# A change to a kernel

A Trainium2 kernel in raw Bass. Each change is traced through the code before it is run; then its result is given, and at the end why.

## The inputs

From the reference program:

~~~python
kernel_name = 'mk_gnn_ffn_d2_gnn_r8_c04f3a'
~~~

The reference program's inputs, by name, type and shape:

~~~text
x: float32 [1250, 768]
src: int32 [20000]
dst: int32 [20000]
L0_gnn_W0: float32 [768, 768]
L0_gnn_al0: float32 [12, 64]
L0_gnn_ar0: float32 [12, 64]
L0_gnn_b0: float32 [768]
L0_gnn_W1: float32 [768, 768]
L0_gnn_al1: float32 [12, 64]
L0_gnn_ar1: float32 [12, 64]
L0_gnn_b1: float32 [768]
L0_gnn_W2: float32 [768, 768]
L0_gnn_al2: float32 [1, 768]
L0_gnn_ar2: float32 [1, 768]
L0_gnn_b2: float32 [768]
L0_ffn_router_w: float32 [8, 768]
L0_ffn_w1: float32 [8, 256, 768]
L0_ffn_w2: float32 [8, 768, 256]
L1_gnn_W1: float32 [768, 2048]
L1_gnn_a1_src: float32 [4, 512]
L1_gnn_a1_dst: float32 [4, 512]
L1_gnn_b1: float32 [2048]
L1_gnn_W2: float32 [2048, 768]
L1_gnn_a2_src: float32 [1, 768]
L1_gnn_a2_dst: float32 [1, 768]
L1_gnn_b2: float32 [768]
L1_ffn_Wg: float32 [768, 8]
L1_ffn_W1: float32 [8, 768, 384]
L1_ffn_b1: float32 [8, 384]
L1_ffn_W2: float32 [8, 384, 768]
L1_ffn_b2: float32 [8, 768]
~~~

## The kernel

This version passes the check below. Parts that the changes do not touch are left out, as marked.

~~~python
from contextlib import ExitStack
import numpy as np
import concourse.bass as bass
from concourse import mybir
F32 = mybir.dt.float32
BF16 = mybir.dt.bfloat16
I16 = mybir.dt.int16
I32 = mybir.dt.int32
ALU = mybir.AluOpType
ACT = mybir.ActivationFunctionType
AX = mybir.AxisListType
N = 1250
P = 125
T = N // P
HALF = N // 2
HT = T // 2
E = 20000
EP = 125
PER = 4
GROUPS = E // (PER * EP)
C = 768
CK = C // 128
EX = 8
NONE = -1.0e30
TINY = 1.0e-30
EPS = 1e-5
RING = 4
YG = 3
SLOPE = 0.2
ST = 128
MAX_TILES = (2 * N) // ST + EX
MIN_TILES = -(-2 * N // ST)
# ... lines 33 to 42 stand in the diff
        w = -(-(total - at) // (parts - n))
        w += w % 2 if at + w < total else 0
        out.append((at, w))
        at += w
    return out
class Step:
    def __init__(self, eng, sem):
        self.eng, self.sem, self.base, self.k = eng, sem, 0, 0
    def add(self, instruction):
        instruction.then_inc(self.sem, 1)
        self.k += 1
    def wait(self):
        self.eng.wait_ge(self.sem, self.base + self.k)
    def enter(self, i, per_round):
        self.kept = self.base + self.k
        self.base, self.k, self.per = self.kept + i * per_round, 0, per_round
    def leave(self, rounds):
        assert self.k == self.per, (self.k, self.per)
        self.base, self.k = self.kept + rounds * self.per, 0
class Gat:
    def __init__(self, name, heads, width, k_tiles, prep, spill, add_z, signals, before):
        self.inner = before if before is not None and before.batched else None
        self.name, self.H, self.D, self.KT = name, heads, width, k_tiles
        self.F = heads * width
        self.K = k_tiles * 128
        self.prep, self.spill, self.add_z = prep, spill, add_z
        self.batched = width == 64
        self.groups = [(g, min(4, k_tiles - g)) for g in range(0, k_tiles, 4)]
        if spill:
            self.chunks = [(h * width, width) for h in range(heads)]
            self.ring = 2
        else:
            self.chunks = [(0, self.F // 2), (self.F // 2, self.F // 2)]
            self.ring = 4 if self.batched else 2
        self.cols = [(0, width + 1)] if self.batched else [(0, width // 2), (width // 2, width // 2 + 1)]
        bias = prep == "elu"
        self.vectors = 48 if bias else 32
        G, NC, of = len(self.groups), len(self.chunks), [(heads + 1) // 2, heads // 2]
        banks = 2 * heads if self.batched else T * heads
        own = not self.batched
        laid = heads - own
        of_dma = [n - own * (u == 0) for u, n in enumerate(of)]
        told = 0 if heads == 1 else 1
        self.totals = dict(
            w_in=[16] * 2, v_in=self.vectors, scored=T, x_in=[16 * HT * (not spill and self.inner is None)] * 2, x_free=T, half_prep=T, mid=T, prepped=T, tp_ready=G * T, xt_ready=G * T,
# ... lines 88 to 95 stand in the diff
        if before is not None:
            for k in self.totals:
                had, more = before.since[k], before.totals[k]
                self.since[k] = [x + y for x, y in zip(had, more)] if isinstance(had, list) else had + more
        self.el_spread = signals["el_spread"]
        self.r_first = signals["r_first"]
        self.r_spread = signals["r_spread"]
        self.row1_sb = signals["row1_sb"]
        self.row2_sb = signals["row2_sb"]
        self.w_in = signals["w_in"]
        self.v_in = signals["v_in"]
        self.scored = signals["scored"]
        self.scaled = signals["scaled"]
        self.relued = signals["relued"]
        self.t_ready = signals["t_ready"]
        self.added = signals["added"]
        self.rb2_in = signals["rb2_in"]
        self.er_in = signals["er_in"]
        self.r2_in = signals["r2_in"]
        self.x_in = signals["x_in"]
        self.x_free = signals["x_free"]
        self.half_prep = signals["half_prep"]
        self.mid = signals["mid"]
        self.prepped = signals["prepped"]
        self.tp_ready = signals["tp_ready"]
        self.xt_ready = signals["xt_ready"]
        self.zp_ready = signals["zp_ready"]
        self.z_ready = signals["z_ready"]
        self.ones = signals["ones"]
        self.spilled = signals["spilled"]
        self.elt_ready = signals["elt_ready"]
        self.elt_sb = signals["elt_sb"]
        self.el_out = signals["el_out"]
# ... lines 129 to 132 left out
        self.r_out = signals["r_out"]
        self.rb_in = signals["rb_in"]
# ... lines 135 to 142 left out
class Moe:
    def __init__(self, name, inner, balanced, bias, sem):
        self.name, self.I, self.IC, self.balanced, self.bias = name, inner, inner // 128, balanced, bias
# ... lines 146 to 178 left out
            self.b2_in = s("b2_in")
            self.gt_ready = s("gt_ready")
            self.gt_sb = s("gt_sb")
            self.gb_ready = s("gb_ready")
            self.gb_free = s("gb_free")
        self.y_done = s("y_done")
        self.stored = s("stored")
def graph_transformer(nc, A, out):
    ctx = ExitStack()
    with ctx:
        sems = []
        def sem(name):
            s = ctx.enter_context(nc.semaphore(name))
            sems.append(s)
            return s
        def sb(name, shape, dt=F32):
            return ctx.enter_context(nc.sbuf_tensor(name, shape, dt))
        AT = sb("edge_counts", [P, T, N], I16)
        MB = sb("no_edge_bias", [P, T, N], BF16)
        ident = sb("ident", [128, 128])
        noti = sb("not_ident", [P, P], BF16)
        elr = sb("elr", [P, T * 24])
        el2 = sb("el2", [P, T * 12])
        el8 = sb("el8", [P, T * 12])
        spread = sb("spread", [P + 1, P])
        small = sb("small", [128, 256])
        ARENA = 38400
        arena = sb("arena", [128, ARENA])
        def carve(at, parts, width):
            assert at + width <= ARENA, (at, width)
            return arena[0:parts, at:at + width]
        P_AT, P_W = 0, 12500
# ... lines 211 to 216 stand in the diff
        MADE_AT = KEPT_AT + 304
        YG_AT = MADE_AT + 2 * 2048
        assert YG_AT + YG * 2 * C + CK * 2 * P + 384 <= ACC_AT
        Ph = [carve(P_AT + h * T * HALF, P, T * HALF).rearrange("p (s d) -> p s d", s=T) for h in range(2)]
        psum = ctx.enter_context(nc.psum_tensor("psum", [128, 8 * 512], F32))
        banks = [psum[:, i * 512:(i + 1) * 512] for i in range(8)]
        def dram(name, shape, dt=F32):
            return nc.dram_tensor(name, shape, dt, kind="Internal").ap()
        el_rows = dram("el_rows", (24, N))
        r_rows = dram("r_rows", (12, 2 * T, P))
        z_heads = dram("z_heads", (4, N, 512))
        raw3 = dram("raw3", (N, 2048))
        x2 = dram("x2", (N, C))
        xn_rows = dram("xn_rows", (N, C))
        y_rows = dram("y_rows", (MAX_TILES * ST, C))
        by_tile = lambda a: a.rearrange("(t p) f -> p t f", p=P)
        over = lambda row, parts=P: row.partition_broadcast(parts)
        signals = dict(
            w_in=[sem("w_in0"), sem("w_in1")],
            v_in=sem("v_in"),
            el_spread=sem("el_spread"),
            r_first=sem("r_first"),
            r_spread=sem("r_spread"),
            row1_sb=sem("row1_sb"),
            row2_sb=sem("row2_sb"),
            scaled=sem("scaled"),
            scored=sem("scored"),
            relued=sem("relued"),
            t_ready=sem("t_ready"),
            added=sem("added"),
            rb2_in=[sem("rb2_in0"), sem("rb2_in1")],
            er_in=[sem("er_in0"), sem("er_in1")],
# ... lines 249 to 267 left out
            r_out=[sem("r_out0"), sem("r_out1")],
            rb_in=[sem("rb_in0"), sem("rb_in1")],
            z_in=[sem("z_in0"), sem("z_in1")],
            e_ready=sem("e_ready"),
            leaned=sem("leaned"),
            p_ready=sem("p_ready"),
            p_free=sem("p_free"),
            ag_ready=sem("ag_ready"),
            out_done=sem("out_done"),
            stored=[sem("stored0"), sem("stored1")],
        )
        layers = []
        for args in [
            ("g0", 12, 64, CK, "ln", False, True),
            ("g1", 12, 64, CK, "elu", False, True),
            ("g2", 1, C, CK, "elu", False, True),
            ("g3", 4, 512, CK, "ln", True, False),
            ("g4", 1, C, 16, "elu", False, False),
        ]:
            layers.append(Gat(*args, signals, layers[-1] if layers else None))
        moes = [Moe("m0", 256, True, False, sem), Moe("m1", 384, False, True, sem)]
        for n, L in enumerate(layers):
            L.W, L.al, L.ar = [(A["L0_gnn_W0"], A["L0_gnn_al0"], A["L0_gnn_ar0"]),
                               (A["L0_gnn_W1"], A["L0_gnn_al1"], A["L0_gnn_ar1"]),
                               (A["L0_gnn_W2"], A["L0_gnn_al2"], A["L0_gnn_ar2"]),
                               (A["L1_gnn_W1"], A["L1_gnn_a1_src"], A["L1_gnn_a1_dst"]),
                               (A["L1_gnn_W2"], A["L1_gnn_a2_src"], A["L1_gnn_a2_dst"])][n]
            L.src = [A["x"], None, None, None, raw3][n]
            L.src_bias = [None, A["L0_gnn_b0"], A["L0_gnn_b1"], None, A["L1_gnn_b1"]][n]
            L.dst = raw3
            L.w_sb = carve(P_AT, 128, L.KT * L.F).rearrange("p (k f) -> p k f", k=L.KT)
            at = S_AT
            if L.spill:
# ... lines 301 to 312 stand in the diff
            if L.batched:
# ... lines 314 to 322 stand in the diff
            if L.batched:
                L.erb = [carve(at + u * N, P, N) for u in range(2)]
                at += 2 * N
                L.r2 = [carve(at + half * 3 * HALF, P + 1, 3 * HALF).rearrange("p (u d) -> p u d", u=3) for half in range(2)]
                at += 6 * HALF
                L.ex = [carve(at + u * HALF, P, HALF) for u in range(4)]
                L.elt = carve(at, 24, N)
# ... lines 330 to 335 stand in the diff
                L.e = [carve(at + u * HALF, P, HALF) for u in range(2)]
                at += 2 * HALF
                L.m = [carve(at + u * HALF, P, HALF) for u in range(2)]
                at += 2 * HALF
            if L.H > 1:
                L.junk = carve(at, P, HALF).bitcast(BF16)
                at += HALF
                width = HT * 64 if L.batched else L.D
                L.og = [carve(at + u * width, P, width) for u in range(2)]
                at += 2 * width
                L.rt = [carve(at + u * P, 2 * T, P) for u in range(2)]
                at += 2 * P
            else:
                assert at <= ACC_AT
            if L.spill:
                L.elt = carve(at, 24, N)
            if L.batched:
                L.z = carve(Z_AT, P, T * L.H * 65).rearrange("p (t h f) -> p t h f", t=T, h=L.H)
                L.z_ones = L.z[:, :, :, 64:65]
            elif L.spill:
                L.zh = [carve(Z_AT + u * T * 513, P, T * 513).rearrange("p (t f) -> p t f", t=T) for u in range(2)]
                held = (L.H - 1) * L.D
                L.stage = [carve(ACC_AT + u * held, P, held).rearrange("p (h f) -> p h f", h=L.H - 1) for u in range(2)]
            else:
                L.z = carve(Z_AT, P, T * (C + 1)).rearrange("p (t f) -> p t f", t=T)
                L.z_ones = L.z[:, :, C:C + 1]
            L.elr = elr[:, 0:T * 2 * L.H].rearrange("p (t h) -> p t h", t=T)
            L.el2 = el2[:, 0:T * L.H].rearrange("p (t h) -> p t h", t=T)
            L.el8 = el8[:, 0:T * L.H].rearrange("p (t h) -> p t h", t=T)
        for n, M in enumerate(moes):
            M.res, M.raw_bias = [(A["x"], A["L0_gnn_b2"]), (x2, A["L1_gnn_b2"])][n]
            layers[2 + 2 * n].moe = M
            M.dst = [x2, out][n]
# ... lines 369 to 382 left out
            assert at <= Z_AT and xt_late + 2 * CK * P <= P_AT + T * HALF
# ... lines 384 to 391 left out
            assert Z_END + 3 * C + P + ST <= S_AT
# ... lines 393 to 410 left out
            M.rows = carve(at + LIST, ST, 1).bitcast(I32)
            at += LIST + 1
            M.onesq = carve(at, P, P)
            assert at + P <= MADE_AT
            at = MADE_AT
# ... lines 416 to 431 left out
            M.in_row = carve(Z_AT, P, 2 * T * ST).rearrange("p (s k) -> p s k", s=2 * T)
            M.yg = [[carve(YG_AT + (2 * v + k) * C, P, C) for k in range(2)] for v in range(YG)]
        G0 = S_AT
        iota = carve(G0, P, N // 2).bitcast(I16)
        at = G0 + HALF
# ... lines 437 to 453 left out
        oh_s = [carve(at + u * HALF, EP, N // 2).bitcast(BF16) for u in range(PER)]
        at += PER * HALF
# ... lines 456 to 459 left out
        a_blk = [carve(at + u * N, P, N) for u in range(2)]
        cuts = split(N, 3)
        CUT = (HALF + 1) // 2
# ... lines 463 to 474 left out
        def graph_sync(e):
            e.dma_start(ident[:, :], A["ident"]).then_inc(gs["in"], 16)
            e.dma_start(iota, over(A["nodes"])).then_inc(gs["in"], 16)
# ... lines 478 to 481 left out
        def load_projection(e, L, part):
            rows = slice(part * L.KT // 2, (part + 1) * L.KT // 2)
            e.dma_start(L.w_sb[:, rows, :], L.W.rearrange("(k p) f -> p k f", p=128)[:, rows, :]).then_inc(L.w_in[part], 16)
        def load_vectors(e, L):
            for u, r in enumerate((L.al, L.ar)):
                e.dma_start(L.al_b[u].rearrange("p h d -> p (h d)"), over(r.rearrange("h d -> (h d)"))).then_inc(L.v_in, 16)
            if L.src_bias is not None:
                e.dma_start(L.xbias, over(L.src_bias)).then_inc(L.v_in, 16)
        def load_residual(e, L, M):
            e.wait_ge(L.r_ready, L.since["r_ready"] + 1)
            e.dma_start(M.wr, M.router.rearrange("(k p) e -> p k e", p=128)).then_inc(M.c_in, 16)
            e.dma_start(M.rbias, over(M.raw_bias)).then_inc(M.c_in, 16)
            e.dma_start(M.lanes, over(A["lanes"])).then_inc(M.c_in, 16)
            e.dma_start(M.order, over(A["order"])).then_inc(M.c_in, 16)
            e.dma_start(M.steps, over(A["steps"])).then_inc(M.c_in, 16)
            e.dma_start(M.node, A["node_ids"]).then_inc(M.c_in, 16)
            e.dma_start(M.before, A["before"]).then_inc(M.c_in, 16)
            if M.bias:
                e.dma_start(M.b1, A["L1_b1"]).then_inc(M.c_in, 16)
            with e.Fori(0, HT) as i:
                for u in range(2):
                    t = 2 * i + u
                    e.wait_ge(L.out_done, L.since["out_done"] + t + 1)
                    e.dma_start(M.rawt[u], by_tile(M.res)[:, t, :]).then_inc(M.x_in[u], 16)
        def gat_sync(e, L):
            if not L.spill:
                load_vectors(e, L)
            if not L.spill and L.inner is None:
                with e.Fori(0, HT) as i:
                    for u in range(2):
                        t = 2 * i + u
                        e.wait_ge(L.x_free, L.since["x_free"] + t + 1)
                        e.dma_start(L.xin[u], by_tile(L.src)[:, t, :]).then_inc(L.x_in[u], 16)
            if L.H == 1:
                load_residual(e, L, L.moe)
                return
            e.wait_ge(L.elt_sb, L.since["elt_sb"] + 3)
            e.dma_start(el_rows[0:2 * L.H, :], L.elt[0:2 * L.H, :]).then_inc(L.el_out, 16)
            e.wait_ge(L.el_out, L.since["el_out"] + 16)
            def load_el(h, u):
                e.dma_start(L.elb[u], over(el_rows[h, :])).then_inc(L.elb_in[u], 16)
            def load_er(h, u):
                e.dma_start(L.erb[u], over(el_rows[h + L.H, :])).then_inc(L.er_in[u], 16)
# ... lines 525 to 537 stand in the diff
                        apart(e)
                    for v in range(3):
                        e.dma_start(L.r2[half][P:P + 1, v, :],
                                    r_rows[h, T + half * HT:T + (half + 1) * HT, :].rearrange("(o t) p -> o (t p)", o=1)
                                    ).then_inc(L.r2_in[half], 16)
                    if half == 0 and more:
                        load_el(h + 2, u)
            def move_r(h, u, i):
                e.wait_ge(L.rt_sb, L.since["rt_sb"] + h)
                e.dma_start(r_rows[h, :, :], L.rt[u]).then_inc(L.r_out[u], 16)
                e.wait_ge(L.r_out[u], L.since["r_out"][u] + 16 * (i + u))
                apart(e)
                e.dma_start(L.rb[u], over(r_rows[h, :, :].rearrange("(r t) p -> r (t p)", r=2))).then_inc(L.rb_in[u], 16)
            def load_z(h, u):
                e.dma_start(L.zh[u][:, :, 0:L.D], by_tile(z_heads[h, :, :])).then_inc(L.z_in[u], 16)
            if L.batched:
                load_el(0, 0)
            load_el(1, 1)
            if L.batched:
                load_er(0, 0)
                load_er(1, 1)
# ... lines 559 to 565 stand in the diff
                with e.Fori(1, L.H // 2 - 1) as i:
                    for u in range(2):
                        rows_of(2 * i + u, u, i, True)
                for u in range(2):
                    rows_of(L.H - 2 + u, u, L.H // 2 - 1, False)
                return
            if L.spill:
                for u in range(2):
                    e.wait_ge(L.spilled[u], L.since["spilled"][u] + 16 * HT)
                e.wait_ge(L.ones, L.since["ones"] + 1)
            load_z(1, 1)
            move_r(1, 1, 0)
            with e.Fori(1, L.H // 2) as i:
                for u in range(2):
                    h = 2 * i + u
                    e.wait_ge(L.r_ready, L.since["r_ready"] + h - 1)
                    load_el(h, u)
                    e.wait_ge(L.p_free, L.since["p_free"] + 2 * h)
                    load_z(h, u)
                    e.wait_ge(L.e_ready, L.since["e_ready"] + 2 + 2 * T * (h - 1))
                    apart(e)
                    move_r(h, u, i)
        def span(e, M, x):
            return (e.value_load(M.span[0:1, bass.ds(x, 1)], min_val=0, max_val=MAX_TILES),
                    e.value_load(M.span[0:1, bass.ds(x + EX, 1)], min_val=0, max_val=MAX_TILES))
        def all_tiles(e, M):
            return e.value_load(M.span[0:1, 2 * EX - 1:2 * EX], min_val=1, max_val=MAX_TILES)
        def moe_sync(e, M, following):
            def load_w(x, u):
                e.dma_start(M.w1s[u], M.w1[x, :, :].rearrange("(k p) i -> p k i", p=128)).then_inc(M.w_in[u], 16)
                e.dma_start(M.w2s[u], M.w2[x, :, :].rearrange("(k p) f -> p k f", p=128)).then_inc(M.w_in[u], 16)
            e.wait_ge(y_clear, 16 * (MAX_TILES - MIN_TILES))
            load_w(0, 0)
# ... lines 599 to 615 left out
            if following is not None:
# ... lines 617 to 621 left out
            if following is not None:
# ... lines 623 to 643 left out
        def gat_to_gat(e, L, following):
            e.wait_ge(L.p_free, L.since["p_free"] + 2 + 2 * L.H - 1)
            load_projection(e, following, 0)
            if following.KT * following.F > T * HALF:
                p_is_free(e, L)
            load_projection(e, following, 1)
            if following.inner is None:
# ... lines 651 to 668 left out
        def gat_gpsimd(e, L):
            def store(h):
                for half in range(2):
                    for d in range(HT):
                        j = half * HT + d
                        e.wait_ge(L.out_done, L.since["out_done"] + 2 + T * h + j + 1)
                        e.dma_start(by_tile(L.dst)[:, j, bass.ds(h * L.D, L.D)],
                                    L.og[j % 2][:, 0:L.D]).then_inc(L.stored[j % 2], 16)
            if L.spill:
                with e.Fori(0, L.H) as h:
                    store(h)
        def moe_gpsimd(e, M):
# ... lines 681 to 685 left out
            at = bass.IndirectOffsetOnAxis(ap=M.rows, axis=0)
            e.tensor_copy(M.rows, M.list[:, 0:1]).then_inc(M.rows_ready, 1)
# ... lines 688 to 690 left out
            with e.Fori(0, n) as g:
                e.wait_ge(M.xg_in, 16 * g + 16)
                apart(e)
                e.tensor_copy(M.rows, M.list[:, bass.ds(g + 1, 1)]).then_inc(M.rows_ready, 1)
# ... lines 695 to 700 left out
            for t in range(T):
                if t >= YG:
                    e.wait_ge(M.y_done, t - YG + 1)
                for k in range(2):
                    at = bass.IndirectOffsetOnAxis(ap=M.slot_i[:, k * T + t:k * T + t + 1], axis=0)
# ... lines 706 to 782 left out
        def block_exponents(j):
            mid = (5 + 2 * (j % 2)) * 512
            return psum[0:P, mid - CUT:mid - CUT + HALF]
        def gat_tensor(e, L):
            G, NC = len(L.groups), len(L.chunks)
# ... lines 788 to 833 left out
            if L.batched:
# ... lines 835 to 849 left out
                    e.wait_ge(L.z_ready, L.since["z_ready"] + RING + NC * T)
                if g == 2:
                    e.wait_ge(L.elt_sb, L.since["elt_sb"] + 1)
                for t in range(4 * g, min(T, 4 * g + 4)):
                    ins = e.transpose(banks[g % 2][0:2 * L.H, (t % 4) * P:(t % 4 + 1) * P], L.elr[:, t, :], ident[0:P, 0:P])
                ins.then_inc(L.elt_ready, 1)
            def turn_r(h, u):
                e.wait_ge(L.r_ready, L.since["r_ready"] + h + 1)
                before = h if L.batched else h - 1
                if not isinstance(before, int) or before > 0:
                    e.wait_ge(L.rt_sb, L.since["rt_sb"] + before)
                e.transpose(banks[0][0:2 * T, 0:P], small[0:P, 64 + u * 2 * T:64 + (u + 1) * 2 * T], ident[0:P, 0:P]).then_inc(L.rt_ready, 1)
            def aggregate(h, u, i, last):
                if L.spill and not (isinstance(h, int) and h == 0):
                    e.wait_ge(L.z_in[u], L.since["z_in"][u] + 16 * (i + u))
                for half in range(2):
                    for d in range(HT):
                        j = half * HT + d
                        e.wait_ge(L.out_done, L.since["out_done"] + T * h + j + 1)
                        for c, (at, w) in enumerate(L.cols):
                            for s in range(T):
                                if d == 0 and c == 0:
                                    e.wait_ge(L.p_ready, L.since["p_ready"] + 4 + 2 * T * h + half * T + s + 1)
                                ins = e.matmul(banks[2 + 2 * (j % 2) + c][0:P, 0:w], Ph[half][:, s, d * P:(d + 1) * P],
                                               (L.zh[u] if L.spill else L.z)[:, s, at:at + w], start=(s == 0), stop=(s == T - 1))
                        ins.then_inc(L.ag_ready, 1)
                        if j == 1 and not last:
                            turn_r(h + 1, 1 - u)
                        if L.H == 1:
                            for t in NODES_AT.get(j, []):
                                turn_nodes(e, L.moe, t)
                    e.matmul(banks[6][0:1, 0:1], ident[:, 0:1], ident[:, 0:1], start=True, stop=True).then_inc(L.p_free, 1)
            def exponents(h, j):
# ... lines 883 to 889 stand in the diff
                    ins = e.matmul(o[:, at:to], spread[:, :], L.r2[half][:, s % 3, at:to], start=True, stop=True)
                ins.then_inc(L.t_ready, 1)
            def sum_tile(h, half, d, part):
                if d == 0 and part == 0:
                    e.wait_ge(L.out_done, L.since["out_done"] + 2 * h + half + 1)
                if d == 0:
                    e.wait_ge(L.p_ready, L.since["p_ready"] + 4 + 2 * T * h + half * T + (part + 1) * HT)
                for s in range(part * HT, (part + 1) * HT):
                    ins = e.matmul(banks[2 + half][0:P, d * 65:(d + 1) * 65], Ph[half][:, s, d * P:(d + 1) * P], L.z[:, s, h, :],
                                   start=(s == 0), stop=(s == T - 1))
                if d == HT - 1 and part == 1:
                    ins.then_inc(L.ag_ready, 1)
                    e.matmul(banks[1][0:1, 0:1], ident[:, 0:1], ident[:, 0:1], start=True, stop=True).then_inc(L.p_free, 1)
            def batched_head(h, u, first, last):
                for j in range(2 * T):
                    half, s = j // T, j % T
                    if s not in ADD_AT:
                        exponents(h, j)
                    if not (first and half == 0):
                        sum_tile(h if half else h - 1, 1 - half, s // 2, s % 2)
                    if j == TURN_EARLY and not last:
                        turn_r(h + 1, 1 - u)
            if L.batched:
                turn_r(0, 0)
                batched_head(0, 0, True, False)
                batched_head(1, 1, False, False)
                with e.Fori(1, L.H // 2 - 1) as i:
                    for u in range(2):
                        batched_head(2 * i + u, u, False, False)
                batched_head(L.H - 2, 0, False, False)
                batched_head(L.H - 1, 1, False, True)
                for d in range(HT):
# ... lines 922 to 1045 left out
        def gat_scalar(e, L):
            G, NC = len(L.groups), len(L.chunks)
            if L is layers[0]:
# ... lines 1049 to 1062 left out
            def keep(t, u, i):
                for c, (at, w) in enumerate(L.chunks):
                    bank = banks[2 + (u * NC + c) % L.ring]
                    e.wait_ge(L.zp_ready, L.since["zp_ready"] + NC * t + c + 1)
                    if L.spill and c == 1:
                        e.wait_ge(L.scored, L.since["scored"] + t + 1)
                    if L.spill and c == 1 and isinstance(i, int) and i == 0:
# ... lines 1070 to 1072 left out
                    if L.spill and c == 1 and not (isinstance(i, int) and i == 0):
                        e.wait_ge(L.spilled[u], L.since["spilled"][u] + 16 * i)
                    apart(e)
                    if L.batched:
                        o = L.z[:, t, at // 64:(at + w) // 64, 0:64]
                        s = bank[0:P, 0:w].rearrange("p (h f) -> p h f", f=64)
                    elif L.spill:
# ... lines 1080 to 1084 left out
                if L.spill:
# ... lines 1086 to 1097 left out
            if L.spill:
                around(0)
            with e.Fori(1 if L.spill else 0, HT - 1) as i:
# ... lines 1101 to 1104 left out
            if L.spill:
                e.wait_ge(moes[0].stored, 16 * T)
            for g in range(3 if L.H > 1 else 0):
                n = min(4, T - 4 * g)
                e.wait_ge(L.elt_ready, L.since["elt_ready"] + g + 1)
                e.activation(L.elt[0:2 * L.H, 4 * g * P:(4 * g + n) * P], banks[g % 2][0:2 * L.H, 0:n * P], ACT.Copy).then_inc(L.elt_sb, 1)
            if L.batched:
                e.wait_ge(L.el_out, L.since["el_out"] + 16)
            e.wait_ge(L.scaled, L.since["scaled"] + 1)
            if L.spill:
                for u in range(2):
                    e.wait_ge(L.spilled[u], L.since["spilled"][u] + 16 * HT)
            def copy_row1(half):
                e.wait_ge(L.r_spread, L.since["r_spread"] + half + 1)
                at = half * HALF
                e.activation(L.rb[0][:, 0, at:at + 4 * P], banks[0][0:P, 0:4 * P], ACT.Copy)
                e.activation(L.rb[0][:, 0, at + 4 * P:at + HALF], banks[4 + 2 * half][0:P, 0:P], ACT.Copy).then_inc(L.row1_sb, 1)
            def first_exps():
                copy_row1(0)
                exps(0, 0, 0, range(2))
                copy_row1(1)
                exps(0, 0, 0, range(2, ROWS_AT))
                if L.H > 1:
                    rows(1, 1)
                exps(0, 0, 0, range(ROWS_AT, 2 * T))
            def rows(h, u):
                e.wait_ge(L.rt_ready, L.since["rt_ready"] + h + L.batched)
                e.activation(L.rt[u], banks[0][0:2 * T, 0:P], ACT.Copy).then_inc(L.rt_sb, 1)
            def exps(h, u, i, js):
                for j in js:
                    half, s = j // T, j % T
                    e.wait_ge(L.leaned, L.since["leaned"] + 2 * T * h + j + 1)
                    e.wait_ge(L.p_ready, L.since["p_ready"] + 2 * T * h + j + 3)
                    apart(e)
# ... lines 1139 to 1144 stand in the diff
                e.activation(L.r2[half][0:P, s % 3, :], L.erb[u][:, half * HALF:(half + 1) * HALF], ACT.Relu,
                             bias=L.el8[:, s, bass.ds(h, 1)], scale=1.0 - SLOPE).then_inc(L.relued, 1)
            def exponentials(h, j):
                half, s = j // T, j % T
                if s in ADD_AT:
                    e.wait_ge(L.added, L.since["added"] + ADDS * h + of_vector(j) + 1)
                    src = L.ex[j % 4]
                else:
                    e.wait_ge(L.t_ready, L.since["t_ready"] + TURNS * h + j - of_vector(j) + 1)
                    src = block_exponents(j)
                e.wait_ge(L.p_ready, L.since["p_ready"] + 2 * T * h + j + 1)
                apart(e)
                e.activation(L.ex[j % 4], src, ACT.Exp, bias=L.el2[:, s, bass.ds(h, 1)]).then_inc(L.e_ready, 1)
            def batched_head(h, u, i, last):
                for j in range(2 * T):
                    exponentials(h, j)
                    if j == ROWS_EARLY and not last:
                        rows(h + 1, 1 - u)
                    if j + 3 < 2 * T:
                        relu(h, u, i, j + 3)
                    elif not last:
                        relu(h + 1, 1 - u, i + u, j + 3 - 2 * T)
            if L.batched:
                relu(0, 0, 0, 0)
                relu(0, 0, 0, 1)
                relu(0, 0, 0, 2)
                rows(0, 0)
                with e.Fori(0, L.H // 2 - 1) as i:
                    for u in range(2):
                        batched_head(2 * i + u, u, i, False)
                batched_head(L.H - 2, 0, L.H // 2 - 1, False)
                batched_head(L.H - 1, 1, L.H // 2 - 1, True)
# ... lines 1177 to 1181 left out
            rows(2, 0)
# ... lines 1183 to 1185 left out
            rows(L.H - 1, 1)
            exps(L.H - 2, 0, i, range(ROWS_AT, 2 * T))
            exps(L.H - 1, 1, i, range(2 * T))
        def moe_scalar(e, M):
# ... lines 1190 to 1214 left out
            def expert(x):
                lo, hi = span(e, M, x)
                with e.Fori(lo, hi) as g:
# ... lines 1218 to 1223 left out
                    for ci in range(M.IC):
                        src = banks[6][:, ci * ST:(ci + 1) * ST]
                        if M.bias:
                            ins = e.activation(M.ht[:, ci, :], src, ACT.Relu, bias=M.b1[:, bass.ds(x, 1), ci])
# ... lines 1228 to 1248 left out
        def graph_vector(e, st):
# ... lines 1250 to 1289 left out
            for b in range(T):
# ... lines 1291 to 1293 left out
                with e.Fori(lo, hi) as j:
                    for u in range(PER):
                        e.wait_ge(gs["used"], PER * (before + j) + u + 1)
                        apart(e)
                        e.tensor_scalar(oh_d[u], iota[:, b * P:(b + 1) * P], e_t[:, 0, u, bass.ds(j, 1)], None, ALU.is_equal)
                        e.tensor_scalar(oh_s[u], iota, e_t[:, 1, u, bass.ds(j, 1)], None, ALU.is_equal).then_inc(gs["oh"], 1)
# ... lines 1300 to 1327 left out
        def gat_vector(e, st, L):
            e.wait_ge(L.v_in, L.since["v_in"] + L.vectors)
            if L.batched or L.inner is None and not L.spill:
                e.memset(L.z_ones, 1.0).then_inc(L.ones, 1)
            def prep(t, u, i):
                if L.spill:
# ... lines 1334 to 1341 left out
                if L.inner is not None:
                    e.wait_ge(L.x_free, L.since["x_free"] + t + 1)
                    by_head = lambda a: a.rearrange("p (h d) -> p h d", d=64)
                    st.add(e.tensor_tensor(by_head(x), L.inner.z[:, t, :, 0:64], by_head(L.xbias), ALU.add))
# ... lines 1346 to 1355 left out
                st.add(e.tensor_tensor(x, x, L.xbias, ALU.add))
# ... lines 1357 to 1360 left out
            def score(t, u):
                e.wait_ge(L.z_ready, L.since["z_ready"] + RING + len(L.chunks) * (t + 1))
                if not L.batched:
                    for h in range(L.H):
                        zt = L.z[:, t, 0:C] if not L.spill else L.stage[u][:, h - 1, :] if h else L.zh[0][:, t, 0:L.D]
# ... lines 1366 to 1385 left out
            if L.inner is not None:
# ... lines 1387 to 1389 left out
            if L.batched:
# ... lines 1391 to 1411 left out
            if not L.batched:
                if L.inner is not None:
# ... lines 1414 to 1416 left out
            if not L.batched:
# ... lines 1418 to 1420 left out
            e.tensor_scalar(L.el8, L.elr[:, :, 0:L.H], 1.0 - SLOPE, None, ALU.mult).then_inc(L.scaled, 1)
            e.wait_ge(L.scaled, L.since["scaled"] + 1)
            def max_tile(h, u, i, t):
                if t == 0:
                    e.wait_ge(L.elb_in[u], L.since["elb_in"][u] + 16 * (i + (1 if L.batched else u)))
# ... lines 1426 to 1428 left out
            def max_end(h, u):
                er = L.elr[:, :, bass.ds(L.H + h, 1)].rearrange("p t o -> p (t o)")
# ... lines 1431 to 1440 left out
            def max_end_half(half):
                own = slice(half * HT, (half + 1) * HT)
                m, er = mx[:, own], L.elr[:, own, L.H:L.H + 1].rearrange("p t o -> p (t o)")
                a, b = v[0][:, own], v[1][:, own]
                r1, r2 = [small[0:P, 64 + r * T + half * HT:64 + r * T + (half + 1) * HT] for r in range(2)]
                st.wait()
                for g in range(2):
                    st.add(e.tensor_tensor(m, m, part[g][:, own], ALU.max))
# ... lines 1449 to 1456 left out
                e.scalar_tensor_tensor(out=r2, in0=er, scalar=SLOPE, in1=b, op0=ALU.mult, op1=ALU.subtract
                                       ).then_inc(L.r_ready if half else L.r_first, 1)
            def copy_row2(half):
                e.wait_ge(L.r_spread, L.since["r_spread"] + half + 1)
                st.wait()
                at = half * HALF
                st.add(e.tensor_copy(L.rb[0][:, 1, at:at + 4 * P], banks[1][0:P, 0:4 * P]))
                st.wait()
                e.tensor_copy(L.rb[0][:, 1, at + 4 * P:at + HALF], banks[5 + 2 * half][0:P, 0:P]).then_inc(L.row2_sb, 1)
            def lean(h, u, i, j):
# ... lines 1467 to 1470 left out
                if h > 0 and j == 0:
                    e.wait_ge(L.rb_in[u], L.since["rb_in"][u] + 16 * (i + u))
                e.wait_ge(L.e_ready, L.since["e_ready"] + 2 * T * h + j + 1)
                cols = slice(half * HALF, (half + 1) * HALF)
                e.scalar_tensor_tensor(out=L.m[j % 2], in0=L.rb[u][:, 0, cols], scalar=L.el8[:, s, h:h + 1], in1=L.rb[u][:, 1, cols],
                                       op0=ALU.add, op1=ALU.max).then_inc(L.leaned, 1)
            def weights(h, j):
# ... lines 1478 to 1481 left out
                counts = AT[:, s, half * HALF:(half + 1) * HALF]
                if L.batched:
                    e.scalar_tensor_tensor(out=Ph[half][:, s, :], in0=L.ex[j % 4], scalar=2.0, in1=counts,
# ... lines 1485 to 1489 left out
            def finish(h, half, tiles=range(HT)):
                rd = rds[half if L.batched else 0]
                if L.batched:
# ... lines 1493 to 1508 left out
                for d in tiles:
                    j = half * HT + d
                    e.wait_ge(L.ag_ready, L.since["ag_ready"] + T * h + j + 1)
                    last = banks[2 + 2 * (j % 2) + 1][0:P, 0:L.cols[1][1]]
                    den = last[:, L.cols[1][1] - 1:L.cols[1][1]]
# ... lines 1514 to 1517 left out
                    if L.H > 1:
                        e.wait_ge(L.stored[j % 2], L.since["stored"][j % 2] + 16 * (HT * h + j // 2))
                    for c, (at, w) in enumerate(L.cols):
                        w -= c
                        src = banks[2 + 2 * (j % 2) + c][0:P, 0:w]
                        if L.H == 1:
                            ins = e.scalar_tensor_tensor(out=L.moe.acc[:, j, at:at + w], in0=src, scalar=rd[:, 1:2],
                                                         in1=L.moe.rawt[j % 2][:, at:at + w], op0=ALU.mult, op1=ALU.add)
                        else:
                            ins = e.tensor_scalar(L.og[j % 2][:, at:at + w], src, rd[:, 1:2], None, ALU.mult)
                    ins.then_inc(L.out_done, 1)
            def ready_nodes(j):
                M, u = L.moe, j % 2
                x = M.rawt[u]
                if j == 0:
                    e.wait_ge(M.c_in, 128 if M.bias else 112)
                e.wait_ge(M.x_in[u], 16 * (j // 2 + 1))
                st.add(e.tensor_tensor(x, x, M.rbias, ALU.add))
                st.wait()
                if L.add_z:
                    st.add(e.tensor_tensor(x, x, L.z[:, j, 0:C], ALU.add))
                    st.wait()
            def norm_nodes(j):
                M, u = L.moe, j % 2
                x = M.acc[:, j, :]
                e.wait_ge(L.out_done, L.since["out_done"] + 2 + j + 1)
                norm_a(e, st, x, u, M.half_prep)
                if 1 < j + 1 < T:
                    ready_nodes(j + 1)
                e.wait_ge(M.xt_ready, 2 * j + 1)
                e.wait_ge(M.xn_out[u], 16 * (j // 2 + 1))
                norm_b(e, st, M.xn[u], x, u, M.mid, j + 1, M.prepped)
# ... lines 1550 to 1560 stand in the diff
                        if j < T:
                            max_tile(1, 1, 0, j)
                            if j == T - 1:
                                max_end(1, 1)
                        else:
                            max_tile(2, 0, 1, j - T)
                    elif more and j % 2 == 0:
                        max_tile(h + 2, u, i + 1, j // 2)
                    if more and j == 2 * T - 1:
                        max_end(h + 2, u)
                    weights(h, j)
                    if j + 3 < 2 * T and (j + 3) % T in ADD_AT:
                        add_r2(h, u, i, j + 3)
                    if not first and j in (1, T + 1):
                        finish(h - 1, j // T)
            FIN = 3 if L.batched else 2 * HT
            if L.batched:
                for t in range(T):
                    max_tile(0, 0, 0, t)
                max_end(0, 0)
            else:
                for half in range(2):
                    max_part(2, range(half * HT, (half + 1) * HT))
                    max_end_half(half)
                if L.spill:
                    st.add(e.memset(L.zh[0][:, :, L.D:L.D + 1], 1.0))
                    e.memset(L.zh[1][:, :, L.D:L.D + 1], 1.0).then_inc(L.ones, 1)
                copy_row2(0)
            FINISH_AT = {3: [0], 7: [1], T - 1: range(2, HT)} if L.H > 1 else {3: [0], 7: [1]}
            def head(h, u, first, last, i):
                at = 0
                lean(h, u, i, 0)
                for j in range(2 * T):
# ... lines 1594 to 1604 left out
                    if before is not None and j % T in FINISH_AT:
# ... lines 1606 to 1608 left out
            if L.batched:
# ... lines 1610 to 1644 left out
        def moe_vector(e, st, M):
# ... lines 1646 to 1679 left out
            most = -(-N // ST)
# ... lines 1681 to 1728 left out
            if M is moes[0]:
# ... lines 1730 to 1764 left out
def kernel(**inputs):
# ... lines 1766 to 1774 left out
    a["nodes"] = np.arange(N, dtype=np.int16)
# ... lines 1776 to 1779 left out
    a["node_ids"] = np.ascontiguousarray(np.tile(np.arange(N).reshape(T, P).T, (1, 2))).astype(np.float32)
# ... lines 1781 to 1784 left out
    out = nc.dram_tensor("out_x", (N, C), F32, kind="ExternalOutput").ap()
# ... lines 1786 to 1788 left out
~~~

## The check

Each version is built for the chip and then run in the instruction-level simulator with its race detector on. The run must end, and the outputs must be finite and agree with the reference within bounds. A version can fail by a data race, a semaphore race, a deadlock, NaN or inf, wrong values, a read of memory that it has not written, or a refusal by the build. The simulator fills memory that was never written with NaN and refuses most reads of bytes that still belong to an earlier tile.

## Change 1, to the kernel above

~~~diff
--- before.py
+++ after.py
@@ -33,10 +33,12 @@
 LIST = 32
 DECAY_STEP = 1.0 - 0.9
 BAL_EPS = 0.01
-ADD_AT = [3, 7, 9]
+ADD_AT = [3, 5, 7, 9]
 ADDS, TURNS = 2 * len(ADD_AT), 2 * (T - len(ADD_AT))
 def of_vector(j):
     return sum(v % T in ADD_AT for v in range(j))
+def rectified(j):
+    return j - of_vector(j)
 def split(total, parts):
     out, at = [], 0
     for n in range(parts):
@@ -88,8 +90,8 @@
             zp_ready=NC * T, z_ready=NC * T, ones=1, spilled=[16 * HT * spill] * 2, elt_ready=3 * told, elt_sb=3 * told, scaled=1, el_out=16 * told,
             elb_in=[16 * n for n in of_dma], r_ready=heads, rt_ready=laid, rt_sb=laid, r_out=[16 * n for n in of_dma],
             el_spread=3 * own, r_first=own, r_spread=2 * own, row1_sb=2 * own, row2_sb=2 * own,
-            rb_in=[16 * n * own for n in of_dma], relued=2 * T * heads * self.batched, t_ready=TURNS * heads * self.batched,
-            added=ADDS * heads * self.batched, rb2_in=[16 * n * self.batched for n in of],
+            rb_in=[16 * n * own for n in of_dma], relued=TURNS * heads * self.batched, t_ready=TURNS * heads * self.batched,
+            added=ADDS * heads * self.batched, rb2_in=[32 * n * self.batched for n in of],
             er_in=[16 * n * self.batched for n in of], r2_in=[48 * heads * self.batched] * 2, z_in=[16 * n * spill for n in of_dma], e_ready=2 * T * heads, leaned=2 * T * heads * (not self.batched),
             p_ready=2 * T * heads, p_free=2 * heads, ag_ready=banks, out_done=banks, stored=[8 * banks * (heads > 1 and not self.batched)] * 2)
         self.since = {k: [0, 0] if isinstance(v, list) else 0 for k, v in self.totals.items()}
@@ -211,6 +213,8 @@
         Z_AT, Z_W = P_AT + P_W, 10260
         S_AT = Z_AT + Z_W
         Z_END = Z_AT + T * (C + 1)
+        ROWS_FROM = Z_AT + T * 12 * 65
+        HEADS_AT = ROWS_FROM + 2 * N
         ACC_AT = S_AT + 2 * N + 6 * HALF
         XN_AT = ACC_AT + T * C
         KEPT_AT = Z_AT + T * 513
@@ -301,12 +305,14 @@
                 L.xin = [carve(XN_AT + u * L.K, P, L.K) for u in range(2)]
                 at = YG_AT + YG * 2 * C
             else:
+                if L.inner is not None:
+                    at = HEADS_AT + 2 * N
                 L.xin = [carve(at + u * L.K, P, L.K) for u in range(2)]
                 at += 2 * L.K
             if L.prep == "elu":
                 L.low = [carve(at + u * L.K, P, L.K) for u in range(2)]
                 at += 2 * L.K
-                L.xbias = carve(Z_AT + T * 12 * 65 if L.inner is not None else at, P, L.K)
+                L.xbias = carve(HEADS_AT + 2 * L.F if L.inner is not None else at, P, L.K)
                 at += L.K
             L.xt = [carve(at + u * L.KT * P, 128, L.KT * P).rearrange("p (k n) -> p k n", k=L.KT) for u in range(2)]
             at += 2 * L.KT * P
@@ -314,9 +320,9 @@
                 L.prod = carve(at, P, L.F).rearrange("p (h d) -> p h d", h=L.H)
             else:
                 L.sjunk = carve(at, P, 384).bitcast(BF16)
-            vectors_at = MADE_AT if L.spill else S_AT - 2 * L.F
+            vectors_at = MADE_AT if L.spill else HEADS_AT if L.inner is not None else S_AT - 2 * L.F
             L.al_b = [carve(vectors_at + u * L.F, P, L.F).rearrange("p (h d) -> p h d", h=L.H) for u in range(2)]
-            at = S_AT
+            at = HEADS_AT if L.batched else S_AT
             if L.H > 1:
                 L.elb = [carve(at + u * N, P, N) for u in range(2)]
                 at += 2 * N
@@ -330,6 +336,7 @@
                 at += 4 * HALF
                 L.rb2 = [carve(at + u * N, P, N) for u in range(2)]
                 at += 2 * N
+                L.rb1 = [carve(ROWS_FROM + u * N, P, N) for u in range(2)]
             else:
                 L.rb = [carve(at + u * 2 * N, P, 2 * N).rearrange("p (r d) -> p r d", r=2) for u in range(min(2, L.H))]
                 at += 2 * N * min(2, L.H)
@@ -525,13 +532,14 @@
             def lay_r2(h, u, i, first, more):
                 e.wait_ge(L.rt_sb, L.since["rt_sb"] + h + 1)
                 apart(e)
-                e.dma_start(r_rows[h, T:2 * T, :], L.rt[u][T:2 * T, :]).then_inc(L.r_out[u], 16)
+                e.dma_start(r_rows[h, :, :], L.rt[u]).then_inc(L.r_out[u], 16)
                 e.wait_ge(L.r_out[u], L.since["r_out"][u] + 16 * (i + 1))
                 apart(e)
                 if not isinstance(i, int) or i > 0:
                     e.wait_ge(L.added, L.since["added"] + ADDS * (h - 1))
                     apart(e)
-                e.dma_start(L.rb2[u], over(r_rows[h, T:2 * T, :].rearrange("t p -> (t p)"))).then_inc(L.rb2_in[u], 16)
+                for rows, r in ((L.rb1, 0), (L.rb2, 1)):
+                    e.dma_start(rows[u], over(r_rows[h, r * T:(r + 1) * T, :].rearrange("t p -> (t p)"))).then_inc(L.rb2_in[u], 16)
                 for half in range(2):
                     if not first:
                         e.wait_ge(L.t_ready, L.since["t_ready"] + TURNS * (h - 1) + TURNS // 2 * (half + 1))
@@ -559,7 +567,7 @@
                 lay_r2(0, 0, 0, True, True)
                 lay_r2(1, 1, 0, False, True)
                 def rows_of(h, u, i, more):
-                    e.wait_ge(L.relued, L.since["relued"] + 2 * T * (h - 1))
+                    e.wait_ge(L.relued, L.since["relued"] + TURNS * (h - 1))
                     apart(e)
                     load_er(h, u)
                     lay_r2(h, u, i, False, more)
@@ -883,7 +891,7 @@
                 half, s = j // T, j % T
                 if s == 0:
                     e.wait_ge(L.r2_in[half], L.since["r2_in"][half] + 48 * (h + 1))
-                e.wait_ge(L.relued, L.since["relued"] + 2 * T * h + j + 1)
+                e.wait_ge(L.relued, L.since["relued"] + TURNS * h + rectified(j) + 1)
                 e.wait_ge(L.e_ready, L.since["e_ready"] + 2 * T * h + j + 1)
                 o = block_exponents(j)
                 for at, to in ((0, CUT), (CUT, HALF)):
@@ -1139,6 +1147,8 @@
                     e.activation(L.e[j % 2], L.m[j % 2], ACT.Exp, bias=L.el2[:, s, bass.ds(h, 1)]).then_inc(L.e_ready, 1)
             def relu(h, u, i, j):
                 half, s = j // T, j % T
+                if s in ADD_AT:
+                    return
                 if j == 0:
                     e.wait_ge(L.er_in[u], L.since["er_in"][u] + 16 * (i + 1))
                 apart(e)
@@ -1550,11 +1560,12 @@
             def add_r2(h, u, i, j):
                 half, s = j // T, j % T
                 if j == ADD_AT[0]:
-                    e.wait_ge(L.rb2_in[u], L.since["rb2_in"][u] + 16 * (i + 1))
-                e.wait_ge(L.relued, L.since["relued"] + 2 * T * h + j + 1)
+                    e.wait_ge(L.rb2_in[u], L.since["rb2_in"][u] + 32 * (i + 1))
                 e.wait_ge(L.p_ready, L.since["p_ready"] + 2 * T * h + j + 1)
                 apart(e)
-                e.tensor_tensor(L.ex[j % 4], L.r2[half][0:P, s % 3, :], L.rb2[u][:, half * HALF:(half + 1) * HALF], ALU.add).then_inc(L.added, 1)
+                cols = slice(half * HALF, (half + 1) * HALF)
+                e.scalar_tensor_tensor(out=L.ex[j % 4], in0=L.rb1[u][:, cols], scalar=L.el8[:, s, bass.ds(h, 1)], in1=L.rb2[u][:, cols],
+                                       op0=ALU.add, op1=ALU.max).then_inc(L.added, 1)
             def batched_head(h, u, i, first, more):
                 for j in range(2 * T):
                     if first:
~~~

### Trace

1. Hunks in order.
 - `ADD_AT` gains 5, so `ADDS` = 8 and `TURNS` = 12; `rectified` is new.
 - Totals: `relued` becomes `TURNS * heads`, `rb2_in` 32 per head.
 - New addresses `ROWS_FROM` and `HEADS_AT`.
 - `xin`, `low`, `xt`, `prod`/`sjunk` and `xbias` move for layers with `inner`.
 - `al_b` moves for these layers; batched buffers start at `HEADS_AT`.
 - New `rb1`.
 - `lay_r2` stores all of `rt` and loads `rb1` and `rb2`.
 - `rows_of` and `exponents` use new `relued` counts.
 - `relu` skips the `ADD_AT` tiles.
 - `add_r2` becomes a `scalar_tensor_tensor` over `rb1`, `el8`, `rb2`.

2. Addresses, in fp32 columns. `Z_AT` = 12500, `S_AT` = 22760, `ROWS_FROM` = 12500 + 7800 = 20300, `HEADS_AT` = 22800. Batched: `elb` 22800–25300, `erb` –27800, `r2` –31550, `ex` –34050 (`elt` 31550–32800 inside it), `rb2` –36550, `junk` –37175, `og` –37815, `rt` –38065. `ARENA` is 38400, so each `carve` assert of these buffers holds, with 335 columns left (1340 bytes). The arena size itself does not change, so SBUF use does not grow.

3. `rb1` is 20300–22800. The batched `z` ends at 20300 and `elb` starts at 22800: no overlap. In g0, `al_b` is at `S_AT - 2 * L.F` = 21224–22760 and `xin[0]` at 22760. Does the `rb1` DMA overwrite `al_b` while it is used? `lay_r2(0, ...)` waits `rt_sb` + 1. That follows `rt_ready`, which follows `r_ready`, raised by Vector after all scores and after `max_end(0, 0)`. The reads of `al_b` and `xin` precede it.

4. g1 and g2 have `inner`. `al_b` 22800–24336 and `xbias` 24336–25104 lie wholly in the preceding layer's `elb`. The DMAs come after `gat_to_gat`, whose first wait is `p_free` + 2 + 24 - 1. With the initial two, that is 23 aggregations done, head 11 half 0 included. `elb[1]` was last read by `max_tile(11)` during head 9 on Vector; the aggregation waited on `p_ready` of head 11. The write is ordered. For g1 itself, `load_el(0, 0)` overwrites `al_b` only after `elt_sb` + 3 and `el_out`, hence after all ten tiles are scored.

5. g1/g2: `xin` 25300–26836, `low` –28372, a hole of `K` –29140, `xt` –30640, `prod` –31408 (g2 `sjunk` –31024). These now lie on the earlier layer's `erb` and on both halves of `r2`, where before only `r2[0]` was touched. Can `xt` be written while `exponents(11, 18)` still reads `r2[1]`? The writer of `xt` needs a transpose of the new layer, behind the exponents in the TensorE queue; by the Trainium skill's TensorE page, matmuls start and complete in program order. Vector's writes of `xin` follow `weights(11, 19)`, whose `e_ready` follows the last `relu` read of `erb`.

6. The other direction: `relu(0, 0, 0, 2)` of g1 writes `r2[0]` slot 2, 29050–29675, over `xt[0]`. Scalar waits on `scaled` before it, and `scaled` follows every score, which follows `z_ready` of the last projection. Closed. `prod` ends at 31408, below `elt` at 31550. In g2, `rb` (22760–25260), `e` and `m` are written after `r_first`, past prep and score; `acc` from 29010 is written only by `finish`.

7. Relu counts. Tiles per half are s = 0, 1, 2, 4, 6, 8, so 12 per head. `rectified(4)` = 3: the wait is for the fourth, which is s = 4. `rectified(10)` = 6: the wait is 7, correct. j = 18: of_vector(18) = 7, so the wait is 12, the last. `rows_of` waits `TURNS * (h - 1)`: all relus up to head h-2, the last readers of `erb[u]`.

8. `r2` slots are `s % 3`: 0, 1, 2, 1, 0, 2. Could relu(4) overwrite slot 1 early? It is issued after `exponentials(1)`, which waited `t_ready` for 1. relu(6) is issued after `exponentials(3)`, later than `exponentials(0)`; relu(8) is later than `exponentials(2)`. relu(h+1, 0) comes after `exponentials(h, 17)`, and slot 0's last reader was tile 6. Safe.

9. PSUM: turned tiles now run 4, 6, 8, 10, all even, so they share banks 4/5. `exponents(6)` waits `e_ready` ≥ 2Th + 7. If `e_ready` starts at 2, as `2 + 2 * T * (h - 1)` in the spill sync indicates, exponentials 0..4 are done and bank 4/5 has been read. The wait counts every j, so it does not depend on which tiles turn.

10. Adds. The guard `(j + 3) % T in ADD_AT` fires for 3, 5, 7, 9, 13, 15, 17, 19: eight, equal to `ADDS`. `of_vector(5)` = 1, so the Scalar wait is for the second. Add 5 writes `ex[1]`: `p_ready` ≥ 2Th + 6 with the offset 4 means weights 0..1 are complete, the last reader of `ex[1]`. In head 0 `ex[1]` also lies on `elt`, but the DMA reading `elt` finished before `elb_in`, on which Vector waited.

11. `rb2_in`: two DMAs of 16 each, wait 32(i+1). Can later increments meet the wait? Head h+2's loads wait `added` ≥ `ADDS * (h + 1)`, so all adds of head h have finished and its wait has passed. First trip 32, last trip (i = 5) 192, and the total is 32 × 6 = 192. The full count also satisfies the Trainium skill's DMA warning about two DMAs sharing one semaphore. The same `added` wait protects `rb1[u]`, last read by head h-2.

12. DRAM: the store `r_rows[h, :, :]` from `L.rt[u]` is (20, 125) on both sides. Rows 0..T are read after `r_out` reached 16(i+1). g1's rewrite of `r_rows[h]` follows g0's `rb2_in` waits through Vector's later `r_ready`. `rt[u]` is rewritten for h+2 only after `load_el(h + 2, u)`, issued behind the `r_out` wait.

13. Values: `rb1` should hold er - m, `rb2` 0.2·er - m. Then max(er - m + 0.8·el, 0.2·er - m) + 0.2·el is leaky(el + er) - m, the form `lean` uses. Does batched `max_end` write the first T columns? Its body is left out. It takes only (h, u), serves the spill layer too (whose `move_r` sends both row sets), and `turn_r` already transposes all 2T columns.

14. Legality: `scalar_tensor_tensor` with ALU.add and ALU.max is the `lean` operation. Both tensor inputs and the `[P, 1]` pointer start at partition 0 in SBUF, so the Vector page's quadrant hang does not apply. `bass.ds(h, 1)` as a Vector scalar has a counterpart in `e_t[:, 0, u, bass.ds(j, 1)]`. `el8` is complete by Vector's own wait on `scaled`.

15. Deadlock? add(5) follows weights(2), which needs exponentials(2) only. Exponentials(5) needs add(5); exponents(6) needs exponentials(4). In sync, the `rb1`/`rb2` loads stand before the `t_ready` waits of the same head, and the `added` wait reaches back to head h-2. No cycle.

16. Forecast: no fault found in the printed lines. The riskiest new access is `rb1` on g0's `al_b` and beside `z`; `e.wait_ge(L.rt_sb, L.since["rt_sb"] + h + 1)` closes it. What remains uncertain is the unseen body of `max_end` and unseen users of columns 20300–22800. A pass is expected.

Verdict before the run: it passes the check (chance of passing: 85 in 100).

### Result

The version passed the check. It also gave the right result on a Trainium2 chip.

## Why change 1 passed

A near version deadlocked:

~~~text
DeadlockException: Deadlock detected!
simulate(): machine quiescent with 14 timeline(s) still parked — deadlock:
  Core 0: ACT waits for DVE, DVE waits for ACT.
  The program has branches, so an instruction said to be still to come may never run.
  Core 0: ACT is stuck at I-8785 (RegisterAlu, just before kernel.py:1167): added (Sem112) is 0 and must be >= 1. DVE I-13154 (TensorScalarPtr, kernel.py:1567) would add 1, but comes 2 instructions after I-13151, where DVE is stuck; 83 more instructions would add to it.
[cut]
~~~

From that version to this one:

~~~diff
--- before.py
+++ after.py
@@ -34,5 +34,5 @@
 DECAY_STEP = 1.0 - 0.9
 BAL_EPS = 0.01
-ADD_AT = [2, 5, 7, 9]
+ADD_AT = [3, 5, 7, 9]
 ADDS, TURNS = 2 * len(ADD_AT), 2 * (T - len(ADD_AT))
 def of_vector(j):
~~~

The place that could most easily break is the lookahead of the Vector adds. `if j + 3 < 2 * T and (j + 3) % T in ADD_AT` comes after `weights(h, j)`, and j starts at 0, so a head never adds a tile below 3. With `ADD_AT = [3, 5, 7, 9]` the guard fires for 3, 5, 7, 9, 13, 15, 17, 19, which is eight, equal to `ADDS`. Add 3 is issued after `weights(h, 0)`, before `weights(h, 3)` needs its exponential.

With `[2, 5, 7, 9]` it fires for 5, 7, 9, 12, 15, 17, 19: seven, with `ADDS` still 8. No instruction adds tile 2. ACT reaches `exponentials(0, 2)`, whose `s in ADD_AT` branch waits for `added` to be at least 1; the message shows 0. DVE's first add is tile 5, behind `weights(0, 2)`. It is stuck two instructions ahead of that add, likely on the `e_ready` of tile 2, which ACT has not raised. The first add and 83 more make 84, which fits seven per head over twelve heads, or seven in each of six emitted bodies in two batched layers.

The deciding rule comes from the code: the smallest entry must be at least the lookahead of 3. The message confirms the ACT/DVE cycle.

The trace in hindsight. The forecast was right. Step 10 decided it: it listed the tiles that the guard reaches and matched eight to `ADDS`. Step 15 tested add(5) after weights(2) but left out the tight pair, add 3 after weights 0, and never stated that an entry below 3 would have no add. Step 16 instead ranked `rb1` as the riskiest access. The start values in steps 4, 9 and 10 were inferred from waits. Step 6, on `acc` being written only by `finish`, rests on the unprinted body of `norm_a`; step 5 on the unprinted writer of `xt`; step 13 on `max_end`. The simulator and chip runs settle the doubt over `max_end`'s first T columns, since the values came out right.

To carry over. When a change edits a list of tiles produced with a fixed lookahead inside a loop from 0, enumerate which tiles the guard really reaches, and compare that count and the smallest entry with what the waits expect.
